# A change to a kernel

A Trainium2 kernel in Tile for eight cores. Each change is traced through the code before it is run; then its result is given, and at the end why.

## The inputs

From the reference program:

~~~python
kernel_name = 'mk_adj_ffn_d1_adj_r2_e188a3'
~~~

The reference program's inputs, by name, type and shape, before any split over the cores:

~~~text
x: bfloat16 [3327, 128]
adj: bfloat16 [3327, 3327]
L0_gnn_gat_W: bfloat16 [3, 128, 128]
L0_gnn_gat_a: bfloat16 [3, 256, 1]
L0_gnn_edge_Wih: bfloat16 [384, 128]
L0_gnn_edge_Whh: bfloat16 [384, 128]
L0_gnn_edge_bih: bfloat16 [384]
L0_gnn_edge_bhh: bfloat16 [384]
L0_gnn_node_Wih: bfloat16 [384, 128]
L0_gnn_node_Whh: bfloat16 [384, 128]
L0_gnn_node_bih: bfloat16 [384]
L0_gnn_node_bhh: bfloat16 [384]
L0_ffn_gamma: bfloat16 [128]
L0_ffn_beta: bfloat16 [128]
L0_ffn_Wr: bfloat16 [128, 8]
L0_ffn_br: bfloat16 [8]
L0_ffn_W1: bfloat16 [8, 128, 256]
L0_ffn_b1: bfloat16 [8, 256]
L0_ffn_W2: bfloat16 [8, 256, 128]
L0_ffn_b2: bfloat16 [8, 128]
~~~

## The kernel

This version passes the check below. Parts that the changes do not touch are left out, as marked.

~~~python
import concourse.bass as bass
from concourse import mybir
from concourse.masks import make_identity
from contextlib import ExitStack
F32 = mybir.dt.float32
BF = mybir.dt.bfloat16
FP = mybir.dt.float16
I32 = mybir.dt.int32
AF = mybir.ActivationFunctionType
ALU = mybir.AluOpType
AX = mybir.AxisListType
N = 3327
R = 416
DUP = 2912
T = 26
PR = 104
G4 = 4
D = 128
Q = 32
W = 80.0
S0 = 5.0
MAGIC = 12582912.0
EPS = 1e-5
def input_shard_spec():
    return {}
def general(tc, ins, out):
# ... lines 27 to 29 left out
    NT, C, NP = 26, 128, 3328
    with ExitStack() as ctx:
        sb = ctx.enter_context(tc.tile_pool(name="gsb", bufs=1))
        ps = ctx.enter_context(tc.tile_pool(name="gps", bufs=1, space=bass.MemoryType.PSUM))
        dr = ctx.enter_context(tc.tile_pool(name="gdr", bufs=1, space=bass.MemoryType.DRAM))
        def T_(shape, dt, name):
            return sb.tile(shape, dt, name="g_" + name)
        idf = T_([128, 128], F32, "idf")
        make_identity(nc, idf[:])
        idb = T_([128, 128], BF, "idb")
        nc.vector.tensor_copy(out=idb[:], in_=idf[:])
        NI = T_([128, 128], BF, "NI")
# ... lines 42 to 44 left out
        pA = ps.tile([128, 512], F32, name="g_pA")
        pB = ps.tile([128, 512], F32, name="g_pB")
        pC = ps.tile([128, 512], F32, name="g_pC")
        pD = ps.tile([128, 512], F32, name="g_pD")
# ... lines 49 to 62 left out
        def transpose(dst, src, rows=128):
            m = src.shape[1]
            nc.tensor.transpose(pA[0:m, 0:rows], src, idf[0:rows, 0:rows])
            nc.vector.tensor_copy(out=dst, in_=pA[0:m, 0:rows])
# ... lines 67 to 78 left out
        WT = T_([128, 3, 128], F32, "WT")
# ... lines 80 to 90 left out
        smT = T_([128, 36], F32, "smT")
# ... lines 92 to 137 left out
        E6 = dr.tile([6, NP], F32, name="g_E6")
        Ar = T_([128, NP], BF, "Ar")
        AT = T_([128, NT, 128], F32, "AT")
        PT = T_([128, NT, 128], F32, "PT")
        MT = T_([128, NT, 128], F32, "MT")
# ... lines 143 to 147 left out
        def load_rows(i):
            r0 = nc.s_assert_within(i * 128 - (i + 7) // 32, 0, N - 128)
            nc.gpsimd.dma_start(out=Ar[:, 0:N], in_=adj[bass.ds(r0, 128), :])
            w = Ar[:, bass.ds(r0, 128)]
            nc.vector.tensor_tensor(out=w, in0=w, in1=NI[:], op=ALU.mult)
            for t in range(NT):
                pt = (pA, pB)[t % 2][:].bitcast(BF)[:, 0:128]
                nc.tensor.transpose(pt, Ar[:, t * 128:(t + 1) * 128], idb[:])
                nc.vector.tensor_copy(out=AT[:, t, :], in_=pt)
            return r0
# ... lines 158 to 187 left out
        xnT = T_([128, 128], F32, "xnT")
# ... lines 189 to 198 left out
        def gru(k, sup, first):
# ... lines 200 to 217 left out
            if first:
                nc.vector.tensor_tensor(out=so[:], in0=gr[:, 2, :], in1=gr[:, 3, :], op=ALU.add)
            else:
                nc.vector.tensor_tensor(out=so[:], in0=so[:], in1=gr[:, 2, :], op=ALU.add)
                nc.vector.tensor_tensor(out=so[:], in0=so[:], in1=gr[:, 3, :], op=ALU.add)
        with tc.For_i(0, NT, 1) as i:
# ... lines 224 to 229 left out
            for t in range(NT):
                nc.tensor.matmul(pC[:, 0:128], lhsT=h[:, t, :], rhs=AT[:, t, :], start=(t == 0), stop=(t == NT - 1))
            nc.vector.tensor_copy(out=sT[0][:], in_=pC[:, 0:128])
            nc.vector.tensor_scalar(out=mp[:], in0=Ar[:], scalar1=0.0, scalar2=None, op0=ALU.is_gt)
            nc.vector.tensor_scalar(out=mm[:], in0=Ar[:], scalar1=0.0, scalar2=None, op0=ALU.is_lt)
            nc.vector.tensor_scalar(out=nb[:], in0=Ar[:], scalar1=0.0, scalar2=-9e15, op0=ALU.is_equal, op1=ALU.mult)
            for k in range(3):
                for s in range(2):
                    nc.gpsimd.dma_start(out=eb[:, s, :], in_=E6[3 * s + k:3 * s + k + 1, :].to_broadcast([128, NP]))
                nc.vector.tensor_tensor(out=att, in0=eb[:, 0, :], in1=mp[:], op=ALU.mult)
                nc.vector.tensor_tensor(out=tm, in0=eb[:, 1, :], in1=mm[:], op=ALU.mult)
# ... lines 241 to 243 left out
                nc.vector.tensor_scalar(out=att, in0=att, scalar1=mx[:], scalar2=None, op0=ALU.subtract)
                nc.scalar.activation(out=tm, in_=att, func=AF.Exp)
                nc.vector.tensor_reduce(out=sm1[:], in_=tm, axis=AX.X, op=ALU.add)
                nc.vector.reciprocal(out=sm1[:], in_=sm1[:])
# ... lines 248 to 269 left out
            nc.tensor.transpose(pA[:, 0:128], xn[:], idf[:])
            nc.vector.tensor_scalar(out=xnT[:], in0=pA[:, 0:128], scalar1=smT[:, 12:13], scalar2=smT[:, 13:14],
                                    op0=ALU.mult, op1=ALU.add)
            nc.vector.tensor_copy(out=xnb[:], in_=xnT[:])
            nc.tensor.matmul(pD[:, 256:264], lhsT=xnT[:], rhs=Wrf[:], start=True, stop=False)
            nc.tensor.matmul(pD[:, 256:264], lhsT=ones[:], rhs=br[:], start=False, stop=True)
            nc.vector.tensor_copy(out=lg[:], in_=pD[:, 256:264])
# ... lines 277 to 279 left out
            nc.vector.tensor_scalar(out=lg[:], in0=lg[:], scalar1=2.0, scalar2=ts[:], op0=ALU.mult, op1=ALU.subtract)
            nc.scalar.activation(out=wf[:], in_=lg[:], func=AF.Tanh, scale=0.5)
            nc.vector.tensor_scalar(out=wf[:], in0=wf[:], scalar1=0.5, scalar2=0.5, op0=ALU.mult, op1=ALU.add)
            nc.vector.tensor_tensor(out=wf[:], in0=wf[:], in1=mk[:], op=ALU.mult)
            for q in range(8):
                for c in range(2):
                    pt = (pA, pB)[c][:, 0:128]
                    nc.tensor.matmul(pt, lhsT=W1[:, q, c * 128:(c + 1) * 128], rhs=xnb[:], start=True, stop=True)
                    nc.scalar.activation(out=gl[:, c, :], in_=pt, func=AF.Gelu,
                                         bias=smT[:, 14 + 2 * q + c:15 + 2 * q + c])
                for c in range(2):
                    nc.tensor.matmul(pC[:, 0:128], lhsT=gl[:, c, :], rhs=W2[:, q, c, :], start=(c == 0), stop=False)
# ... lines 292 to 296 left out
def kernel(tc, ins, outs):
# ... lines 298 to 302 left out
    with ctx:
        dr = ctx.enter_context(tc.tile_pool(name="dr", bufs=1, space=bass.MemoryType.DRAM))
        sb = ctx.enter_context(tc.tile_pool(name="sb", bufs=1))
        wk = ctx.enter_context(tc.tile_pool(name="wk", bufs=2))
        def T_(shape, dt, name):
            return sb.tile(shape, dt, name=name)
        def row0(pid):
            return nc.s_assert_within(pid * R - (pid + 1) // 8, 0, N - R)
# ... lines 311 to 315 left out
        A = [T_([PR, 3328], BF, f"A{g}") for g in range(G4)]
# ... lines 317 to 323 left out
        nc.vector.memset(warm[:], 0.0)
        pid_s = nc.sync.partition_id()
        r0s = row0(pid_s)
        pid_v = nc.vector.partition_id()
# ... lines 328 to 330 left out
        for g in range(3):
            nc.vector.memset(A[g][:, DUP:DUP + 1], 0.0)
        nc.sync.dma_start(out=xo[:], in_=x[bass.ds(r0s, R), :].rearrange("(g p) d -> p g d", g=G4))
        def load_rows(g):
            nc.sync.dma_start(out=A[g][:, 0:DUP], in_=rows[:, g, 0:DUP])
            nc.sync.dma_start(out=A[g][:, DUP + 1:3328], in_=rows[:, g, DUP:3327])
        for g in range(3):
            load_rows(g)
        ones = T_([128, 1], BF, "ones")
        nc.gpsimd.memset(ones[:], 1.0)
        idb = T_([128, 128], BF, "idb")
        make_identity(nc, idb[:])
        idh = T_([128, 128], FP, "idh")
        nc.gpsimd.tensor_copy(out=idh[:], in_=idb[:])
        avg = T_([128, 128], F32, "avg")
        nc.gpsimd.memset(avg[:], 1.0 / 128)
        NI = T_([PR, PR], BF, "NI")
# ... lines 348 to 355 left out
        nc.gpsimd.iota(x7[:, 0, :, :], pattern=[[0, 3], [-1, Q]], base=int(S0), channel_multiplier=0,
                       allow_small_or_imprecise_dtypes=True)
        nc.gpsimd.affine_select(out=x7[:, 0, :, :], in_=x7[:, 0, :, :], compare_op=ALU.is_ge, fill=0.0, base=-6,
                                pattern=[[0, 3], [0, Q]], channel_multiplier=1)
        nc.gpsimd.affine_select(out=x7[:], in_=x7[:], compare_op=ALU.not_equal, fill=1.0, base=0,
                                pattern=[[-3, 2], [-1, 3], [0, Q]], channel_multiplier=1)
        x8 = T_([7, 99], BF, "x8")
        nc.gpsimd.tensor_copy(out=x8[:, 0:96], in_=x7[:, 0, :, :].rearrange("k h q -> k (h q)"))
        nc.gpsimd.tensor_copy(out=x8[:, 96:99], in_=x7[:, 1, :, 0])
        FT = T_([96, R], BF, "FT")
# ... lines 366 to 369 left out
        nc.vector.memset(dm1[:], 1.0)
        nc.scalar.activation(out=dmy[:, 0:1], in_=dm1[:], func=AF.Exp)
        AT = T_([128, T, R], BF, "AT")
        P = T_([128, T, R], BF, "P")
        h = T_([128, T, D], FP, "h")
        hown = T_([PR, G4, D], FP, "hown")
        hT = T_([128, R], FP, "hT")
        dn = T_([PR, G4], F32, "dn")
        pb = ctx.enter_context(tc.tile_pool(name="pb", bufs=1, space=bass.MemoryType.PSUM))
        B = [pb.tile([128, 512], F32, name=f"B{i}") for i in range(8)]
        turn = {"tp": 0, "mp": 0, "xe": 0}
        rings = {"tp": (0, 1, 2, 3), "mp": (5, 6), "xe": (7, 3, 5, 6, 4)}
        def bank(ring, dt):
            k = rings[ring][turn[ring] % len(rings[ring])]
            turn[ring] += 1
            return B[k][:] if dt == F32 else B[k][:].bitcast(dt)
        def tpt(dt=BF):
            return bank("tp", dt)
        def mpt():
            return bank("mp", F32)
        def xet(dt=F32):
            return bank("xe", dt)
        def fill(n, k, w=256):
            for _ in range(n):
                nc.tensor.matmul(B[k][:, 0:w], lhsT=warm[:, 0:128], rhs=warm[:, 0:w], start=True, stop=True)
        def ln_aggr(st, np_, nt, name):
            mv = sb.tile([np_, nt, 2], F32, name="mv_" + name)
            for g in range(nt):
                nc.vector.bn_aggr(out=mv[:, g, :], in_=st[:, g, :])
            return mv
        def rsqrt_steps(var, np_, nt, scale, eps, name):
            v = sb.tile([np_, nt], F32, name="v_" + name)
            ih = sb.tile([np_, nt], I32, name="ih_" + name)
            y = sb.tile([np_, nt], F32, name="y_" + name)
            a = sb.tile([np_, nt], F32, name="a_" + name)
            t = sb.tile([np_, nt], F32, name="t_" + name)
# ... lines 406 to 425 left out
        aT = T_([128, 6], BF, "aT")
        fill(8, 4)
        pt = tpt()
        for i in range(3):
            nc.tensor.transpose(pt[:, i * 128:(i + 1) * 128], Wg[:, i, :], idb[:])
        nc.tensor.transpose(pt[:, 384:390], sma[:], idb[0:6, 0:6])
        nc.scalar.copy(out=WgT[:], in_=pt[:, 0:384].rearrange("p (i m) -> p i m", i=3))
        nc.scalar.copy(out=aT[:], in_=pt[:, 384:390])
        fill(4, 4)
        vp = mpt()
        for i in range(3):
            nc.tensor.matmul(vp[:, i:i + 1], lhsT=WgT[:, i, :], rhs=aT[:, 2 * i:2 * i + 1], start=True, stop=True)
        vf = T_([128, 3], F32, "vf")
        nc.scalar.copy(out=vf[:], in_=vp[:, 0:3])
        pt = tpt()
        for g in range(G4):
            nc.tensor.transpose(pt[:, g * PR:(g + 1) * PR], xo[:, g, :], idb[0:PR, 0:PR])
        xoT = T_([128, G4, PR], BF, "xoT")
        nc.scalar.copy(out=xoT[:], in_=pt[:, 0:R].rearrange("p (g i) -> p g i", g=G4))
        vm = mpt()
        fill(2, 4)
        nc.tensor.matmul(vm[:, 0:3], lhsT=avg[:], rhs=vf[:], start=True, stop=True)
        fill(7, 4)
        BLK = ((0, 9), (9, 9), (18, 8))
        def win(g):
            w = A[g][:, bass.ds(pid_v * R + g * PR, PR)]
            nc.vector.tensor_tensor(out=w, in0=w, in1=NI[:], op=ALU.mult)
        ptv = {}
        def trans(g, b):
            t0, n = BLK[b]
            av = A[g][:].rearrange("r (j t) -> r t j", t=T)
            pv = tpt()[:, 0:n * PR].rearrange("p (k i) -> p k i", i=PR)
            for k in range(n):
                nc.tensor.transpose(pv[:, k, :], av[:, t0 + k, :], idb[0:PR, 0:PR])
            ptv[g, b] = pv
        def evac(g, b, eng):
            t0, n = BLK[b]
            dst = AT[:, t0:t0 + n, g * PR:(g + 1) * PR]
            if eng is nc.scalar:
                nc.scalar.copy(out=dst, in_=ptv.pop((g, b)))
            else:
                nc.vector.tensor_copy(out=dst, in_=ptv.pop((g, b)))
        def mask(g, b):
            t0, n = BLK[b]
            gs = slice(g * PR, (g + 1) * PR)
            nc.vector.tensor_scalar(out=P[:, t0:t0 + n, gs], in0=AT[:, t0:t0 + n, gs], scalar1=0.0, scalar2=None,
                                    op0=ALU.is_gt)
        sto = T_([PR, G4, 6], F32, "sto")
# ... lines 474 to 506 left out
        us = T_([PR, G4, 6], F32, "us")
        nc.scalar.copy(out=us[:], in_=up[0:PR, 0:24].rearrange("p (g k) -> p g k", k=6))
        evac(0, 0, nc.scalar)
        trans(0, 1)
        trans(0, 2)
        fill(2, 4)
        u = T_([PR, G4, 3], F32, "u")
        nc.vector.tensor_tensor(out=u[:], in0=us[:, :, 0:3], in1=us[:, :, 3:6], op=ALU.add)
        nc.vector.tensor_tensor(out=u[:], in0=u[:], in1=rstdo[:].unsqueeze(2).to_broadcast([PR, G4, 3]), op=ALU.mult)
        nc.vector.tensor_tensor(out=pk1[:, :, 9], in0=rstdo[:], in1=pk1[:, :, 8], op=ALU.subtract)
        nc.vector.tensor_copy(out=pk1[:, :, 0:3], in_=u[:])
# ... lines 518 to 534 left out
        def logits(g):
            gs = slice(g * PR, (g + 1) * PR)
            for t in range(T):
                c = t % 4
                nc.tensor.matmul(eps_[32 * c:32 * c + 32, gs], lhsT=u32[:, t, :], rhs=P[:, t, gs], start=(t < 4),
                                 stop=(t >= T - 4))
        def es_copy(lo, hi):
            nc.scalar.copy(out=es[:, lo:hi], in_=eps_[:, lo:hi])
        def logits2(g, e2):
            gs = slice(g * PR, (g + 1) * PR)
            nc.tensor.matmul(e2[0:PR, 3 * g:3 * g + 3], lhsT=es[:, gs], rhs=sel[:], start=True, stop=True)
        def mid1():
            evac(0, 2, nc.scalar)
        mid1()
        scr = dr.tile([16, T * 10], BF, name="scr")
        nc.sync.dma_start(out=scr[:].rearrange("a f -> (a f)").rearrange("(g p k) -> p g k", g=G4, k=10), in_=pk1[:])
        ua = T_([128, T, 10], BF, "ua")
        uf = ua[:].rearrange("p t k -> p (t k)")
# ... lines 553 to 568 left out
        mask(0, 2)
        fill(5, 4)
        evac(1, 2, nc.vector)
        nc.vector.memset(xsb[0:1, 0:1, 0:1], 0.0)
        nc.vector.memset(xsb[96:128, 25:26, 127:128], 0.0)
        nc.sync.dma_start(out=xsb[0:112], in_=x[0:2912, :].rearrange("(p t) d -> p t d", t=T))
        nc.sync.dma_start(out=xsb[112:128], in_=x[2911:3327, :].rearrange("(p t) d -> p t d", t=T))
        wraw = {}
        for nm in ("edge_Wih", "edge_Whh", "node_Wih", "node_Whh"):
            w = T_([128, 3, 128], BF, "raw_" + nm)
            nc.sync.dma_start(out=w[:], in_=ins[pre + nm].rearrange("(c n) k -> n c k", c=3))
            wraw[nm] = w
        for k, nm in enumerate(("edge_bih", "edge_bhh", "node_bih", "node_bhh")):
            nc.sync.dma_start(out=sm[3 * k:3 * k + 3, :], in_=ins[pre + nm].rearrange("(c n) -> c n", c=3))
        nc.sync.dma_start(out=sm[12:13, :], in_=ins["L0_ffn_gamma"].rearrange("(o d) -> o d", o=1))
        nc.sync.dma_start(out=sm[13:14, :], in_=ins["L0_ffn_beta"].rearrange("(o d) -> o d", o=1))
        nc.sync.dma_start(out=sm[14:30, :], in_=ins["L0_ffn_b1"].rearrange("e (c p) -> (e c) p", c=2))
        win(2)
        mask(1, 0)
# ... lines 588 to 592 left out
        mask(1, 1)
        fill(4, 4)
        evac(2, 2, nc.vector)
        win(3)
# ... lines 597 to 626 left out
        def norm(t, eng):
            if eng is nc.scalar:
                nc.scalar.activation(out=h[:, t, :], in_=xsb[:, t, :], func=AF.Identity, bias=nmr[:, t:t + 1],
                                     scale=rstd[:, t:t + 1])
            else:
                eng.tensor_scalar(out=h[:, t, :], in0=xsb[:, t, :], scalar1=mean[:, t:t + 1],
                                  scalar2=rstd[:, t:t + 1], op0=ALU.subtract, op1=ALU.mult)
# ... lines 634 to 636 left out
        def ah(lo, hi):
            for t in range(lo, hi):
                nc.tensor.matmul(nsp[:, 0:R], lhsT=h[:, t, :], rhs=AT[:, t, :], start=(t == 0), stop=(t == T - 1))
        ah(0, 4)
        e = T_([PR, G4, 3], F32, "e")
# ... lines 642 to 651 left out
        nc.vector.tensor_copy(out=pk[:, :, 0:3], in_=sM[:])
        nc.scalar.activation(out=pk[:, :, 3:6], in_=fr[:], func=AF.Exp)
        for t in range(14, 18):
            norm(t, nc.gpsimd)
# ... lines 656 to 663 left out
        nc.vector.memset(W1[0:1, 0:1, 0:1], 0.0)
        nc.sync.dma_start(out=W1[:], in_=ins["L0_ffn_W1"].rearrange("e d h -> d e h"))
        nc.sync.dma_start(out=W2[:], in_=ins["L0_ffn_W2"].rearrange("e (c p) d -> p e c d", c=2))
        nc.sync.dma_start(out=b2[:], in_=ins["L0_ffn_b2"][:, :])
        nc.sync.dma_start(out=Wr[:], in_=ins["L0_ffn_Wr"][:, :])
        nc.sync.dma_start(out=br[:], in_=ins["L0_ffn_br"].rearrange("(o e) -> o e", o=1))
        nc.sync.dma_start(out=xq[:], in_=x[bass.ds(r0s, R), :].rearrange("(p g) d -> p g d", g=G4))
        nc.sync.dma_start(out=dnb[:], in_=adj[:, :].flatten()[bass.ds(r0s * (N + 1), R, N + 1)].rearrange(
            "(p g) -> p g", g=G4))
        for t in range(18, T):
            norm(t, nc.gpsimd)
        smT = T_([128, 30], F32, "smT")
        wT = {}
        def wprep(nm):
            pt = tpt()
            for c in range(3):
                nc.tensor.transpose(pt[:, c * 128:(c + 1) * 128], wraw[nm][:, c, :], idb[:])
            w = T_([128, 3, 128], BF, "T_" + nm)
            nc.scalar.copy(out=w[:], in_=pt[:, 0:384].rearrange("p (c n) -> p c n", c=3))
            wT[nm] = w
        wprep("node_Wih")
        wprep("edge_Whh")
        wprep("node_Whh")
        wprep("edge_Wih")
        fill(4, 4)
        pt = tpt()
        nc.tensor.transpose(pt[:, 0:30], sm[:], idb[0:30, 0:30])
        nc.scalar.copy(out=smT[:], in_=pt[:, 0:30])
        bsum = T_([128, 2, 3], F32, "bsum")
        bh = T_([128, 2, 3], F32, "bh")
        bq = T_([128, 2], F32, "bq")
        nc.gpsimd.tensor_tensor(out=bsum[:, 0, :], in0=smT[:, 0:3], in1=smT[:, 3:6], op=ALU.add)
        nc.gpsimd.tensor_tensor(out=bsum[:, 1, :], in0=smT[:, 6:9], in1=smT[:, 9:12], op=ALU.add)
        nc.gpsimd.tensor_scalar(out=bh[:], in0=bsum[:], scalar1=0.5, scalar2=None, op0=ALU.mult)
        nc.gpsimd.tensor_scalar(out=bq[:, 0:1], in0=smT[:, 5:6], scalar1=0.5, scalar2=None, op0=ALU.mult)
        nc.gpsimd.tensor_scalar(out=bq[:, 1:2], in0=smT[:, 11:12], scalar1=0.5, scalar2=None, op0=ALU.mult)
        nc.gpsimd.tensor_copy(out=dn[:], in_=dnb[:])
        Wc = T_([128, 3, 384], FP, "Wc")
        hns = [T_([128, R], (F32, FP)[k], f"hn{k}") for k in range(2)]
        whalf = T_([128, 128], BF, "whalf")
        bnn = T_([128, 1], F32, "bnn")
        half = T_([128, 1], F32, "half")
        def wc_part(i):
            cp = tpt(F32)
            nc.tensor.matmul(cp[:, 0:384], lhsT=WgT[:, i, :], rhs=wT["node_Wih"][:].rearrange("m c n -> m (c n)"),
                             start=True, stop=True)
            nc.scalar.mul(out=Wc[:, i, :], in_=cp[:, 0:384], mul=1.0 / 3)
        def hn_part(k):
            ps = tpt(F32)
            nm = ("edge_Whh", "node_Whh")[k]
            nc.tensor.matmul(ps[:, 0:R], lhsT=wT[nm][:, 2, :], rhs=hT[:], start=True, stop=True)
            nc.scalar.activation(out=hns[k][:], in_=ps[:, 0:R], func=AF.Identity, bias=bq[:, k:k + 1], scale=0.5)
        def own_part():
            pt = tpt(FP)
            for g in range(G4):
                nc.tensor.transpose(pt[:, g * PR:(g + 1) * PR], hown[:, g, :], idh[0:PR, 0:PR])
            nc.scalar.copy(out=hT[:], in_=pt[:, 0:R])
        for g in range(G4):
            nc.scalar.activation(out=hown[:, g, :], in_=xo[:, g, :], func=AF.Identity, bias=nmo[:, g:g + 1],
                                 scale=rstdo[:, g:g + 1])
        Wrg = T_([128, 8], F32, "Wrg")
# ... lines 725 to 727 left out
        def router_const():
            nc.gpsimd.tensor_scalar(out=whalf[:], in0=wT["node_Whh"][:, 2, :], scalar1=0.5, scalar2=0.0, op0=ALU.mult,
                                    op1=ALU.add)
            nc.gpsimd.tensor_tensor(out=bnn[:], in0=smT[:, 8:9], in1=bq[:, 1:2], op=ALU.add)
            nc.gpsimd.memset(half[:], 0.5)
            nc.gpsimd.tensor_scalar(out=Wrg[:], in0=Wr[:], scalar1=smT[:, 12:13], scalar2=None, op0=ALU.mult)
            nc.gpsimd.tensor_copy(out=Wrh[:, 0:8], in_=Wrg[:])
            nc.gpsimd.tensor_tensor(out=Wrh[:, 8:16], in0=Wrg[:], in1=Wrh[:, 0:8], op=ALU.subtract)
            nc.gpsimd.tensor_copy(out=bt[:], in_=smT[:, 13:14])
            ps = tpt(F32)
            nc.tensor.matmul(ps[0:PR, 0:8], lhsT=bt[:].to_broadcast([128, PR]), rhs=Wr[:], start=True, stop=False)
            nc.tensor.matmul(ps[0:PR, 0:8], lhsT=ones1[:, 0:PR], rhs=br[:], start=False, stop=True)
            nc.scalar.copy(out=cbc[:], in_=ps[0:PR, 0:8])
        Gt = T_([128, T, 96], BF, "Gt")
        sp = [B[4], B[3]]
        rings["tp"] = (0, 1, 2)
        GB = ((0, 5), (5, 5), (10, 4), (14, 4), (18, 4), (22, 4))
        xps = {}
        def expand(b):
            t0, n = GB[b]
            xp = mpt()
            xpv = xp[:, 0:99 * n].rearrange("p (k c) -> p k c", c=99)
            for k in range(n):
                nc.tensor.matmul(xpv[:, k, :], lhsT=ev[:, t0 + k, :], rhs=x8[:], start=True, stop=True)
            gs_ = wk.tile([128, 5, 3], F32, name="gs_")
            nc.vector.tensor_copy(out=gs_[:, 0:n, :], in_=xpv[:, :, 96:99])
            nc.vector.scalar_tensor_tensor(
                out=Gt[:, t0:t0 + n, :].rearrange("p k (h q) -> p k h q", q=Q),
                in0=xpv[:, :, 0:96].rearrange("p k (h q) -> p k h q", q=Q), scalar=0.0,
                in1=gs_[:, 0:n, :].unsqueeze(3).to_broadcast([128, n, 3, Q]), op0=ALU.is_equal, op1=ALU.mult)
        def S_mm(gg, t0, n):
            for t in range(t0, t0 + n):
                for g in gg:
                    nc.tensor.matmul(sp[g // 2][0:PR, g % 2 * 96:(g % 2 + 1) * 96], lhsT=P[:, t, g * PR:(g + 1) * PR],
                                     rhs=Gt[:, t, :], start=(t == 0 and g == gg[0]), stop=(t == T - 1),
                                     skip_group_check=True)
# ... lines 764 to 785 left out
        GT = T_([96, T, 128], BF, "GT")
        i1b = iot1[0:PR].unsqueeze(1).to_broadcast([PR, 6, Q])
        def softmax_half(b):
            S = sp[b][0:PR, 0:192].rearrange("p (a q) -> p a q", q=Q)
            tq = wk.tile([PR, 6, Q], F32, name="tq")
            nc.vector.scalar_tensor_tensor(out=tq[:], in0=S, scalar=0.0, in1=i1b, op0=ALU.is_gt, op1=ALU.mult)
            qs = wk.tile([PR, 6], F32, name="qs")
            nc.vector.tensor_reduce(out=qs[:], in_=tq[:], axis=AX.X, op=ALU.max)
            nc.vector.tensor_tensor(out=tq[:], in0=tq[:], in1=qs[:].unsqueeze(2).to_broadcast([PR, 6, Q]),
                                    op=ALU.subtract)
            ee = wk.tile([PR, 6, Q], F32, name="ee")
            nc.scalar.activation(out=ee[:], in_=tq[:], func=AF.Exp, scale=W)
            nc.vector.tensor_tensor(out=tq[:], in0=ee[:], in1=S, op=ALU.mult)
            den = wk.tile([PR, 6], F32, name="den")
# ... lines 800 to 802 left out
            Fr = wk.tile([PR, 6, Q], BF, name="Fr")
            nc.vector.tensor_tensor(out=Fr[:], in0=ee[:], in1=den[:].unsqueeze(2).to_broadcast([PR, 6, Q]),
                                    op=ALU.mult)
            return Fr
        def softmax_out(b, Fr):
            pt = tpt()
            for g in range(2):
                nc.tensor.transpose(pt[0:96, g * PR:(g + 1) * PR],
                                    Fr[:, 3 * g:3 * g + 3, :].rearrange("p h q -> p (h q)"), idb[0:PR, 0:PR])
            dst = FT[:, 2 * PR * b:2 * PR * (b + 1)]
            (nc.vector.tensor_copy if b else nc.scalar.copy)(out=dst, in_=pt[0:96, 0:2 * PR])
        def gt_part(t0, eng):
            n = min(8, T - t0)
            pt = tpt()
            for k in range(n):
                nc.tensor.transpose(pt[0:96, k * 128:(k + 1) * 128], Gt[:, t0 + k, :], idb[:])
            (nc.scalar.copy if eng is nc.scalar else nc.vector.tensor_copy)(
                out=GT[:, t0:t0 + n, :], in_=pt[0:96, 0:n * 128].rearrange("q (k j) -> q k j", j=128))
        Fr0 = softmax_half(0)
# ... lines 822 to 835 left out
        ah(18, 22)
        nsT = T_([128, R], FP, "nsT")
        sw = T_([PR, G4 * 3], F32, "sw")
        wv = T_([PR, G4 * 3], BF, "wv")
# ... lines 840 to 846 left out
        def gate(ps, c, wh, xs, with_h):
            mm = [(wh[:, c, :], hT)] if with_h else []
            mm += [(wx(c), xx) for wx, xx in xs]
            for j, (l, r) in enumerate(mm):
                nc.tensor.matmul(ps[:, 0:R], lhsT=l, rhs=r[:], start=(j == 0), stop=(j == len(mm) - 1))
        xs_e = [(lambda c: wT["edge_Wih"][:, c, :], nsT)]
        er = T_([128, R], FP, "er")
        ez = T_([128, R], FP, "ez")
        en = T_([128, R], F32, "en")
        en2 = T_([128, R], F32, "en2")
        enb = T_([128, R], FP, "enb")
        def edge_part(k):
            if k == 0:
                nc.scalar.copy(out=nsT[:], in_=nsp[:, 0:R])
            elif k == 1:
                ps = B[0]
                gate(ps, 0, wT["edge_Whh"], xs_e, True)
                nc.scalar.activation(out=er[:], in_=ps[:, 0:R], func=AF.Tanh, bias=bh[:, 0, 0:1], scale=0.5)
                nc.gpsimd.tensor_scalar(out=er[:], in0=er[:], scalar1=1.0, scalar2=1.0, op0=ALU.mult, op1=ALU.add)
                nc.gpsimd.tensor_tensor(out=en2[:], in0=er[:], in1=hns[0][:], op=ALU.mult)
            elif k == 2:
                ps = B[1]
                gate(ps, 2, wT["edge_Whh"], xs_e, False)
                nc.scalar.activation(out=en[:], in_=ps[:, 0:R], func=AF.Identity, bias=smT[:, 2:3])
                nc.gpsimd.tensor_tensor(out=en[:], in0=en[:], in1=en2[:], op=ALU.add)
            elif k == 3:
                ps = B[2]
                gate(ps, 1, wT["edge_Whh"], xs_e, True)
                nc.scalar.activation(out=ez[:], in_=ps[:, 0:R], func=AF.Tanh, bias=bh[:, 0, 1:2], scale=0.5)
                nc.gpsimd.tensor_scalar(out=ez[:], in0=ez[:], scalar1=0.5, scalar2=0.5, op0=ALU.mult, op1=ALU.add)
        def negatives(lo, hi):
            for k in range(lo, hi, 2):
                nc.gpsimd.tensor_scalar(out=P[:, k:k + 2, PR:R], in0=AT[:, k:k + 2, PR:R], scalar1=0.0, scalar2=None,
                                        op0=ALU.min)
        def bad_sum(lo, hi):
            for t in range(lo, hi):
                if t < T:
                    nc.tensor.matmul(B[0][0:1, 0:R - PR], lhsT=ones[:], rhs=P[:, t, PR:R], start=(t == 0),
                                     stop=False, skip_group_check=True)
                else:
                    t -= T
                    nc.tensor.matmul(B[0][0:1, 0:256], lhsT=ones[0:PR], rhs=A[0][:, t * 256:(t + 1) * 256],
                                     start=False, stop=False, skip_group_check=True)
        eap = ctx.enter_context(tc.tile_pool(name="eap", bufs=10))
        acc = B[0:3]
        negs = iter(range(0, T, 2))
        def negative(n=1):
            for _ in range(n):
                k = next(negs, None)
                if k is not None:
                    negatives(k, k + 2)
# ... lines 898 to 900 left out
        def e_trio(t):
            Es = []
            for i in range(3):
                E = xet()
# ... lines 905 to 907 left out
            for i in (1, 0, 2):
                EA = eap.tile([128, R], FP, name="EA")
                if i == 1 and t % 4 != 3:
                    nc.vector.tensor_tensor(out=EA[:], in0=Es[i][:, 0:R], in1=AT[:, t, :], op=ALU.mult)
                else:
                    Eb = eap.tile([128, R], BF, name="Eb")
                    nc.scalar.copy(out=Eb[:], in_=Es[i][:, 0:R])
                    nc.vector.tensor_tensor(out=EA[:], in0=Eb[:], in1=AT[:, t, :], op=ALU.mult)
                EAs[t, i] = EA
        LA = 2
        ed = T_([128, R], FP, "ed")
        eo = T_([128, R], FP, "eo")
        for t in range(T + LA):
            if t < T:
# ... lines 922 to 930 left out
            if t >= LA:
                for i in range(3):
                    nc.tensor.matmul(acc[i][:, 0:R], lhsT=h[:, t - LA, :], rhs=EAs.pop((t - LA, i))[:],
                                     start=(t == LA), stop=(t == T + LA - 1))
            if t == 13:
                nc.scalar.activation(out=enb[:], in_=en[:], func=AF.Tanh)
            if t == 15:
                nc.gpsimd.tensor_tensor(out=ed[:], in0=hT[:], in1=enb[:], op=ALU.subtract)
# ... lines 939 to 941 left out
                negative()
        negative(13)
        oT = [T_([128, R], FP, f"oT{i}") for i in range(3)]
        nc.scalar.copy(out=oT[0][:], in_=acc[0][:, 0:R])
        nc.vector.tensor_copy(out=oT[1][:], in_=acc[1][:, 0:R])
        nc.scalar.copy(out=oT[2][:], in_=acc[2][:, 0:R])
        xs_n = [(lambda c, i=i: Wc[:, i, c * 128:(c + 1) * 128], oT[i]) for i in range(3)]
        nr = T_([128, R], FP, "nr")
        nz = T_([128, R], FP, "nz")
        nn = T_([128, R], F32, "nn")
        nb = T_([128, R], FP, "nb")
        nd = T_([128, R], FP, "nd")
        so = T_([128, R], FP, "so")
        zc = T_([128, R], FP, "zc")
        zh = T_([128, R], FP, "zh")
        pr, pz, pn = xet(), xet(), xet()
        parts = ((pr, 0, wT["node_Whh"][:, 0, :]), (pz, 1, wT["node_Whh"][:, 1, :]), (pn, 2, whalf[:]))
        for ps, c, w in parts:
            nc.tensor.matmul(ps[:, 0:R], lhsT=w, rhs=hT[:], start=True, stop=False)
            for i in range(3):
                nc.tensor.matmul(ps[:, 0:R], lhsT=Wc[:, i, c * 128:(c + 1) * 128], rhs=oT[i][:], start=False,
                                 stop=(i == 2))
        nc.scalar.activation(out=nr[:], in_=pr[:, 0:R], func=AF.Tanh, bias=bh[:, 1, 0:1], scale=0.5)
        nc.scalar.activation(out=nz[:], in_=pz[:, 0:R], func=AF.Tanh, bias=bh[:, 1, 1:2], scale=0.5)
        nc.vector.tensor_tensor(out=nd[:], in0=nr[:], in1=hns[1][:], op=ALU.mult)
        nc.vector.tensor_scalar(out=zh[:], in0=nz[:], scalar1=0.5, scalar2=0.5, op0=ALU.mult, op1=ALU.add)
        nc.vector.tensor_tensor(out=nn[:], in0=pn[:, 0:R], in1=nd[:], op=ALU.add)
        nc.scalar.activation(out=zc[:], in_=nz[:], func=AF.Identity, scale=-0.5, bias=half[:])
        nc.scalar.activation(out=nb[:], in_=nn[:], func=AF.Tanh, bias=bnn[:])
        nc.scalar.activation(out=dmy[:, 1:2], in_=nb[0:1, 0:1], func=AF.Gelu)
        nc.vector.tensor_tensor(out=zh[:], in0=zh[:], in1=hT[:], op=ALU.mult)
        nc.vector.tensor_tensor(out=zh[:], in0=zh[:], in1=eo[:], op=ALU.add)
        nc.vector.tensor_tensor(out=so[:], in0=nb[:], in1=zc[:], op=ALU.mult)
        nc.vector.tensor_tensor(out=so[:], in0=so[:], in1=zh[:], op=ALU.add)
        bad_sum(0, 12)
        pt = xet(FP)
        sov = so[:].rearrange("d (p g) -> d g p", g=G4)
        for g in range(G4):
            nc.tensor.transpose(pt[0:PR, g * 128:(g + 1) * 128], sov[:, g, :], idh[:])
        bad_sum(12, 13 + T)
        nc.tensor.matmul(B[0][0:1, 0:12], lhsT=ones[0:PR], rhs=wv[:], start=False, stop=True, skip_group_check=True)
        bad = T_([1, 8], F32, "bad")
        bada = T_([1, 8, 8], F32, "bada")
        badj = T_([1, R - PR], F32, "badj")
        nc.vector.memset(bad[:], 0.0)
        fill(3, 1, 512)
        x2 = T_([PR, G4, D], F32, "x2")
        st2 = T_([PR, G4, 6], F32, "st2")
        for g in range(G4):
            nc.vector.scalar_tensor_tensor(out=x2[:, g, :], in0=pt[0:PR, g * 128:(g + 1) * 128],
                                           scalar=dn[:, g:g + 1], in1=xq[:, g, :], op0=ALU.mult, op1=ALU.add)
        for g in range(G4):
            nc.vector.bn_stats(out=st2[:, g, :], in_=x2[:, g, :])
        mv2 = ln_aggr(st2, PR, G4, "2")
        for rs2 in rsqrt_steps(mv2[:, :, 1], PR, G4, 1.0 + EPS, EPS * EPS, "2"):
            pass
        xnh = T_([PR, G4, D], FP, "xnh")
        nmr2 = T_([PR, G4], F32, "nmr2")
        nc.vector.scalar_tensor_tensor(out=nmr2[:], in0=mv2[:, :, 0], scalar=-1.0, in1=rs2[:], op0=ALU.mult,
                                       op1=ALU.mult)
        pt = xet(FP)
        for g in range(G4):
            if g % 2 == 0:
                nc.vector.tensor_scalar(out=xnh[:, g, :], in0=x2[:, g, :], scalar1=mv2[:, g, 0:1],
                                        scalar2=rs2[:, g:g + 1], op0=ALU.subtract, op1=ALU.mult)
            else:
                nc.scalar.activation(out=xnh[:, g, :], in_=x2[:, g, :], func=AF.Identity, bias=nmr2[:, g:g + 1],
                                     scale=rs2[:, g:g + 1])
            nc.tensor.transpose(pt[:, g * PR:(g + 1) * PR], xnh[:, g, :], idh[0:PR, 0:PR])
            fill(1, 1)
        xnT = T_([128, R], BF, "xnT")
        xhT = T_([128, R], FP, "xhT")
        nc.vector.tensor_scalar(out=xnT[:, 0:2 * PR], in0=pt[:, 0:2 * PR], scalar1=smT[:, 12:13],
                                scalar2=smT[:, 13:14], op0=ALU.mult, op1=ALU.add)
        nc.scalar.activation(out=xnT[:, 2 * PR:R], in_=pt[:, 2 * PR:R], func=AF.Identity, bias=smT[:, 13:14],
                             scale=smT[:, 12:13])
        nc.scalar.activation(out=badj[:], in_=B[0][0:1, 0:R - PR], func=AF.Copy, accum_out=bad[:, 0:1])
        with tc.collective(replica_groups=[list(range(8))], shared_outs=[bada[:]], sems=1) as cc:
            (recv,) = cc.sems
            inc = cc.remote_dma_broadcast_einops(bada[:], bad[:], remote_sem=recv, repeat="R p f -> S p R f")
            cc.wait_inc(recv, inc, acquire=[bada[:]])
        nc.vector.tensor_copy(out=xhT[:], in_=pt[:, 0:R])
        g1s = {}
        def up_proj(j):
            e_, c = divmod(j, 2)
            ps = xet()
            nc.tensor.matmul(ps[:, 0:R], lhsT=W1[:, e_, c * 128:(c + 1) * 128], rhs=xnT[:], start=True, stop=True)
            g1 = P[:, j, :]
            nc.scalar.activation(out=g1, in_=ps[:, 0:R], func=AF.Gelu, bias=smT[:, 14 + j:15 + j])
            g1s[j] = g1
        rings["xe"] = (7, 5, 6, 4)
        turn["xe"] = 0
        for j in range(4):
            up_proj(j)
        lp = acc[1]
        for g in range(G4):
            nc.tensor.matmul(lp[0:PR, 16 * g:16 * g + 16], lhsT=xhT[:, g * PR:(g + 1) * PR], rhs=Wrh[:], start=True,
                             stop=True)
        lg = T_([PR, G4, 8], F32, "lg")
        lpv = lp[0:PR, 0:64].rearrange("p (g k) -> p g k", k=16)
        nc.vector.tensor_tensor(out=lg[:], in0=lpv[:, :, 0:8], in1=cbc[:].unsqueeze(1).to_broadcast([PR, G4, 8]),
                                op=ALU.add)
        nc.vector.tensor_tensor(out=lg[:], in0=lpv[:, :, 8:16], in1=lg[:], op=ALU.add)
        top = T_([PR, G4, 8], F32, "top")
        for g in range(G4):
            nc.vector.max(out=top[:, g, :], in_=lg[:, g, :])
        tsum = T_([PR, G4], F32, "tsum")
        nc.vector.tensor_tensor(out=tsum[:], in0=top[:, :, 0], in1=top[:, :, 1], op=ALU.add)
        msk = T_([PR, G4, 8], F32, "msk")
        nc.vector.tensor_tensor(out=msk[:], in0=lg[:], in1=top[:, :, 1:2].to_broadcast([PR, G4, 8]), op=ALU.is_ge)
        dl = T_([PR, G4, 8], F32, "dl")
        nc.vector.scalar_tensor_tensor(out=dl[:], in0=lg[:], scalar=2.0,
                                       in1=tsum[:].unsqueeze(2).to_broadcast([PR, G4, 8]), op0=ALU.mult,
                                       op1=ALU.subtract)
        nc.scalar.activation(out=dl[:], in_=dl[:], func=AF.Tanh, scale=0.5)
        nc.vector.tensor_scalar(out=dl[:], in0=dl[:], scalar1=0.5, scalar2=0.5, op0=ALU.mult, op1=ALU.add)
        wf = T_([PR, G4, 8], F32, "wf")
        wfb = T_([PR, G4, 8], BF, "wfb")
        nc.vector.tensor_tensor(out=wfb[:], in0=dl[:], in1=msk[:], op=ALU.mult)
        nc.vector.tensor_tensor(out=wf[:], in0=dl[:], in1=msk[:], op=ALU.mult)
        y = [acc[2][0:PR, (g % 2) * D:(g % 2 + 1) * D] if g < 2 else B[3][0:PR, (g % 2) * D:(g % 2 + 1) * D]
             for g in range(G4)]
        yv = [bk[0:PR, 0:2 * D].rearrange("p (g d) -> p g d", g=2) for bk in (acc[2], B[3])]
        ye = {0: acc[0], 1: acc[1]}
        def down(j):
            e_, c = divmod(j, 2)
            for g in range(G4):
                nc.tensor.matmul(ye[e_][0:PR, g * D:(g + 1) * D], lhsT=g1s[j][:, g * PR:(g + 1) * PR],
                                 rhs=W2[:, e_, c, :], start=(c == 0 and g == 0), stop=(c == 1 and g == G4 - 1),
                                 skip_group_check=True)
        def add(e_, gg):
            for g in gg:
                nc.vector.scalar_tensor_tensor(out=x2[:, g, :], in0=ye[e_][0:PR, g * D:(g + 1) * D],
                                               scalar=wf[:, g, e_:e_ + 1], in1=x2[:, g, :], op0=ALU.mult, op1=ALU.add)
        wpss = {}
        def spread(k, bk):
            wpss[k] = bk[:].bitcast(BF)
            for c in range(2):
                for g in range(G4):
                    o = c * R + g * PR
                    nc.tensor.transpose(wpss[k][:, o:o + PR],
                                        wfb[:, g, 2 * k + c:2 * k + c + 1].to_broadcast([PR, 128]), idb[0:PR, 0:PR])
        def spread_out(k):
            nc.vector.tensor_copy(out=AT[:, 16 + 2 * k:18 + 2 * k, :],
                                  in_=wpss[k][:, 0:2 * R].rearrange("p (c i) -> p c i", c=2))
        def weigh(j):
            eng = nc.gpsimd if j < 8 else nc.vector
            eng.tensor_tensor(out=AT[:, j, :], in0=g1s[j], in1=AT[:, 16 + j // 2, :], op=ALU.mult)
        def down_w(j):
            for g in range(G4):
                nc.tensor.matmul(y[g], lhsT=AT[:, j, g * PR:(g + 1) * PR], rhs=W2[:, j // 2, j % 2, :],
                                 start=False, stop=(j == 15), skip_group_check=True)
        up_proj(4)
        down(0)
        up_proj(5)
        down(1)
        up_proj(6)
        down(2)
        up_proj(7)
        down(3)
        up_proj(8)
        wT8 = T_([8, R], BF, "wT8")
        spread(1, B[3])
        pt = acc[2][:].bitcast(BF)
        for g in range(G4):
            nc.tensor.transpose(pt[0:8, g * PR:(g + 1) * PR], wfb[:, g, :], idb[0:PR, 0:PR])
        add(0, (0, 1))
        spread_out(1)
        for j in range(4, 8):
            weigh(j)
        add(0, (2, 3))
        nc.scalar.copy(out=wT8[:], in_=pt[0:8, 0:R])
        up_proj(9)
        up_proj(10)
        spread(2, B[3])
        add(1, (0, 1))
        spread_out(2)
        up_proj(11)
        up_proj(12)
        for g in range(G4):
            nc.tensor.matmul(y[g], lhsT=wT8[:, g * PR:(g + 1) * PR], rhs=b2[:], start=(g % 2 == 0),
                             stop=False, skip_group_check=True)
        spread(3, acc[0])
        weigh(8)
        weigh(9)
        spread_out(3)
        add(1, (2, 3))
        down_w(4)
        up_proj(13)
        down_w(8)
        up_proj(14)
        down_w(5)
        down_w(9)
        weigh(10)
        weigh(11)
        weigh(12)
        up_proj(15)
        down_w(6)
        down_w(10)
        down_w(11)
        weigh(13)
        weigh(14)
        weigh(15)
        down_w(7)
        for j in range(12, 16):
            down_w(j)
        res = [T_([PR, 2, D], BF, f"res{b}") for b in range(2)]
        for b in range(2):
            nc.vector.tensor_tensor(out=res[b][:], in0=yv[b], in1=x2[:, 2 * b:2 * b + 2, :],
                                    op=ALU.add)
        fm = T_([1, 1], F32, "fm")
        fi = T_([1, 1], I32, "fi")
        nc.vector.tensor_reduce(out=fm[:], in_=bada[:], axis=AX.XY, op=ALU.add)
        nc.vector.tensor_scalar(out=fi[:], in0=fm[:], scalar1=0.0, scalar2=None, op0=ALU.is_lt)
        order.close()
        every = [T_([PR, 8, 2 * D], BF, f"every{b}") for b in range(2)]
        with tc.collective(replica_groups=[list(range(8))], shared_outs=[every[0][:], every[1][:]], sems=2) as cc:
            incs = [cc.remote_dma_broadcast_einops(every[b][:], res[b][:].rearrange("p g d -> p (g d)"),
                                                   remote_sem=cc.sems[b], repeat="R p f -> S p R f")
                    for b in range(2)]
            for b in range(2):
                cc.wait_inc(cc.sems[b], incs[b], acquire=[every[b][:]])
        for b in range(2):
            o = out[0:7 * R, :].rearrange("(r p g) d -> p r g d", p=PR, g=G4)
            nc.sync.dma_start(out=o[:, :, 2 * b:2 * b + 2, :],
                              in_=every[b][:, 0:7, :].rearrange("p r (g d) -> p r g d", g=2))
            o = out[2915:3327, :].rearrange("(p g) d -> p g d", g=G4)
            nc.scalar.dma_start(out=o[:, 2 * b:2 * b + 2, :],
                                in_=every[b][1:PR, 7, :].rearrange("p (g d) -> p g d", g=2))
        nc.scalar.dma_start(out=out[2912:2913, :], in_=every[0][0:1, 7, D:2 * D])
        nc.scalar.dma_start(out=out[2913:2915, :].rearrange("(o g) d -> o (g d)", o=1), in_=every[1][0:1, 7, :])
        flag = nc.values_load(fi[0:1, 0:1], min_val=0, max_val=1 << 20)
    with tc.If(flag > 0, preferred_fallthrough_block=False):
        general(tc, ins, out)
~~~

## The check

Each version is built for the chip and then run in the instruction-level simulator with its race detector on. The run must end, and the outputs must be finite and agree with the reference within bounds. A version can fail by a data race, a semaphore race, a deadlock, NaN or inf, wrong values, a read of memory that it has not written, or a refusal by the build. The simulator fills memory that was never written with NaN and refuses most reads of bytes that still belong to an earlier tile. Tile gives a tile its slot at its first write; tiles of one tag take their slots in the order in which the code first writes them, while other ready work may be reordered; a deadlock over slots is found when the kernel is built. The race detector takes semaphore waits and drains, with what follows from them, as order. Queue order serves between TensorE's matmuls and transposes, except in the row-tile case below; on another engine it does not order a compute instruction's write after an earlier compute instruction's read, whatever the distance. It also counts as data races, when nothing orders them, two engines on one PSUM bank and 32-partition quadrant, reads included; two matmuls from different row tiles of one tiling mode into one bank and quadrant; and two Pool instructions in which different Q7 cores both read or both write the same 16 partitions, the cores being counted from each operand's start partition. A wait on an engine's compute instruction covers its earlier compute instructions. Most reads of SBUF or PSUM bytes last written under another tensor's name are refused, padding included.

## Change 1, to the kernel above

~~~diff
--- before.py
+++ after.py
@@ -984,7 +984,7 @@
         bada = T_([1, 8, 8], F32, "bada")
         badj = T_([1, R - PR], F32, "badj")
         nc.vector.memset(bad[:], 0.0)
-        fill(3, 1, 512)
+        fill(1, 1)
         x2 = T_([PR, G4, D], F32, "x2")
         st2 = T_([PR, G4, 6], F32, "st2")
         for g in range(G4):
@@ -999,7 +999,7 @@
         nmr2 = T_([PR, G4], F32, "nmr2")
         nc.vector.scalar_tensor_tensor(out=nmr2[:], in0=mv2[:, :, 0], scalar=-1.0, in1=rs2[:], op0=ALU.mult,
                                        op1=ALU.mult)
-        pt = xet(FP)
+        pts = [xet(FP), xet(FP)]
         for g in range(G4):
             if g % 2 == 0:
                 nc.vector.tensor_scalar(out=xnh[:, g, :], in0=x2[:, g, :], scalar1=mv2[:, g, 0:1],
@@ -1007,14 +1007,17 @@
             else:
                 nc.scalar.activation(out=xnh[:, g, :], in_=x2[:, g, :], func=AF.Identity, bias=nmr2[:, g:g + 1],
                                      scale=rs2[:, g:g + 1])
-            nc.tensor.transpose(pt[:, g * PR:(g + 1) * PR], xnh[:, g, :], idh[0:PR, 0:PR])
+        for g in range(G4):
+            nc.tensor.transpose(pts[g // 2][:, g % 2 * PR:(g % 2 + 1) * PR], xnh[:, g, :], idh[0:PR, 0:PR])
             fill(1, 1)
         xnT = T_([128, R], BF, "xnT")
         xhT = T_([128, R], FP, "xhT")
-        nc.vector.tensor_scalar(out=xnT[:, 0:2 * PR], in0=pt[:, 0:2 * PR], scalar1=smT[:, 12:13],
+        nc.vector.tensor_scalar(out=xnT[:, 0:2 * PR], in0=pts[0][:, 0:2 * PR], scalar1=smT[:, 12:13],
                                 scalar2=smT[:, 13:14], op0=ALU.mult, op1=ALU.add)
-        nc.scalar.activation(out=xnT[:, 2 * PR:R], in_=pt[:, 2 * PR:R], func=AF.Identity, bias=smT[:, 13:14],
+        nc.scalar.activation(out=xnT[:, 2 * PR:R], in_=pts[1][:, 0:2 * PR], func=AF.Identity, bias=smT[:, 13:14],
                              scale=smT[:, 12:13])
+        for b in range(2):
+            nc.vector.tensor_copy(out=xhT[:, b * 2 * PR:(b + 1) * 2 * PR], in_=pts[b][:, 0:2 * PR])
         nc.scalar.activation(out=badj[:], in_=B[0][0:1, 0:R - PR], func=AF.Copy, accum_out=bad[:, 0:1])
         with tc.collective(replica_groups=[list(range(8))], shared_outs=[bada[:]], sems=1) as cc:
             (recv,) = cc.sems
@@ -1059,9 +1062,9 @@
         wfb = T_([PR, G4, 8], BF, "wfb")
         nc.vector.tensor_tensor(out=wfb[:], in0=dl[:], in1=msk[:], op=ALU.mult)
         nc.vector.tensor_tensor(out=wf[:], in0=dl[:], in1=msk[:], op=ALU.mult)
-        y = [acc[2][0:PR, (g % 2) * D:(g % 2 + 1) * D] if g < 2 else B[3][0:PR, (g % 2) * D:(g % 2 + 1) * D]
+        y = [acc[2][0:PR, (g % 2) * D:(g % 2 + 1) * D] if g < 2 else acc[0][0:PR, (g % 2) * D:(g % 2 + 1) * D]
              for g in range(G4)]
-        yv = [bk[0:PR, 0:2 * D].rearrange("p (g d) -> p g d", g=2) for bk in (acc[2], B[3])]
+        yv = [bk[0:PR, 0:2 * D].rearrange("p (g d) -> p g d", g=2) for bk in (acc[2], acc[0])]
         ye = {0: acc[0], 1: acc[1]}
         def down(j):
             e_, c = divmod(j, 2)
@@ -1101,16 +1104,18 @@
         down(3)
         up_proj(8)
         wT8 = T_([8, R], BF, "wT8")
+        pt = acc[2][:].bitcast(BF)
+        for g in range(G4):
+            nc.tensor.transpose(pt[0:8, g * PR:(g + 1) * PR], wfb[:, g, :], idb[0:PR, 0:PR])
         spread(1, B[3])
-        pt = acc[2][:].bitcast(BF)
-        for g in range(G4):
-            nc.tensor.transpose(pt[0:8, g * PR:(g + 1) * PR], wfb[:, g, :], idb[0:PR, 0:PR])
-        add(0, (0, 1))
+        nc.vector.tensor_copy(out=wT8[:], in_=pt[0:8, 0:R])
+        for e_ in (6, 7):
+            nc.sync.dma_start(out=AT[:, 16 + e_, :], in_=wT8[e_:e_ + 1, :].unsqueeze(1).to_broadcast([1, 128, R]))
+        add(0, (0,))
         spread_out(1)
         for j in range(4, 8):
             weigh(j)
-        add(0, (2, 3))
-        nc.scalar.copy(out=wT8[:], in_=pt[0:8, 0:R])
+        add(0, (1, 2, 3))
         up_proj(9)
         up_proj(10)
         spread(2, B[3])
@@ -1121,10 +1126,8 @@
         for g in range(G4):
             nc.tensor.matmul(y[g], lhsT=wT8[:, g * PR:(g + 1) * PR], rhs=b2[:], start=(g % 2 == 0),
                              stop=False, skip_group_check=True)
-        spread(3, acc[0])
         weigh(8)
         weigh(9)
-        spread_out(3)
         add(1, (2, 3))
         down_w(4)
         up_proj(13)
@@ -1142,9 +1145,11 @@
         weigh(13)
         weigh(14)
         weigh(15)
+        down_w(12)
+        down_w(13)
         down_w(7)
-        for j in range(12, 16):
-            down_w(j)
+        down_w(14)
+        down_w(15)
         res = [T_([PR, 2, D], BF, f"res{b}") for b in range(2)]
         for b in range(2):
             nc.vector.tensor_tensor(out=res[b][:], in0=yv[b], in1=x2[:, 2 * b:2 * b + 2, :],
~~~

### Trace

1. The hunks in order.
 - a: `fill(3, 1, 512)` becomes `fill(1, 1)`, bank B[1].
 - b: `pt = xet(FP)` becomes `pts = [xet(FP), xet(FP)]`, one more turn of ring "xe".
 - c: transposes of `xnh` go to `pts[g // 2]`, two groups to a bank, in a loop of their own. `xnT` reads `pts[0]` and `pts[1]`. Two vector copies fill the halves of `xhT` before `badj`.
 - d: `y[2]`, `y[3]` and `yv[1]` move from B[3] to `acc[0]` (B[0]).
 - e: the `wfb` transposes into `acc[2]` precede `spread(1, B[3])`. `wT8` is copied by vector, and two sync DMAs write `AT[:, 22, :]` and `AT[:, 23, :]`. The `add(0, ...)` calls are regrouped.
 - f: `spread(3, acc[0])` and `spread_out(3)` go.
 - g: the tail `down_w` order becomes 12, 13, 7, 14, 15.

2. Banks of hunk b. The ring is `(3, 4, 5, 6, 7)` from trip 2 on, with the turn set back to 0 there. The body of `e_trio` is partly left out; its printed `for i in range(3): E = xet()` takes three turns per trip. If nothing else takes a turn, trips 2 to 25 use turns 0 to 71, `pr, pz, pn` take 72 to 74 (B[5], B[6], B[7]), the `so` transposes take 75 (B[3]), and `pts` takes 76 and 77 (B[4], B[5]). B[5] held `pr`, already read by the `nr` activation. Then `rings["xe"] = (7, 5, 6, 4)` and turn 0: `up_proj(0)` takes B[7], `up_proj(1)` B[5], `up_proj(2)` B[6]. Tile makes `up_proj(1)`, and `up_proj(3)` in B[4], wait for the readers of `pts`. No conflict among these.

3. Halves of hunk c. For g=0 the output is `pts[0][:, 0:104]`, g=1 `pts[0][:, 104:208]`, g=2 `pts[1][:, 0:104]`, g=3 `pts[1][:, 104:208]`. The copies put them into `xhT[:, 0:208]` and `xhT[:, 208:416]`. These indices agree with the old layout, so at this point `xhT` is right.

4. Does anything else still use the old name `pt`? Hunk c ends at `(recv,) = cc.sems`, new line 1023, and the next hunk begins at new line 1062. After the collective stands the unaltered line `nc.vector.tensor_copy(out=xhT[:], in_=pt[:, 0:R])`. It is not among the removed lines; the offset between old and new numbers stays 3 from the end of hunk c to the next header (1059 to 1062). It therefore still runs, later in program order on the same tile, and Tile orders it after the new copies.

5. What is `pt` there? The assignment at `pts` no longer rebinds it. The last binding is the earlier `pt = xet(FP)` that received `nc.tensor.transpose(pt[0:PR, g * 128:(g + 1) * 128], sov[:, g, :], idh[:])`. So `xhT` is overwritten by that bank: partitions 0 to 103, columns 0 to 415, hold `so` laid out as node by feature, not the normalised feature by node. The source is legal and of matching shape [128, 416], so the build has nothing to object to.

6. What lies in partitions 104 to 127? The `so` transposes write only `0:PR` = 0 to 103. Turn 75 reuses the bank of turn 70, five back, whatever the starting offset, provided no unseen take comes between. Turn 70 is `E` number 1 of t=25, read over all 128 partitions by `in0=Es[i][:, 0:R]`. So those bytes are written, under the same name of the bank, in 1664 bytes, of which the copy reads 832. Neither a never-written read nor another tensor's name arises.

7. Those bytes are fp32 words now read as fp16. Each of 24 × 208 = 4992 words gives a high half and a low half. The high half has an all-ones fp16 exponent only for huge numbers. The low half consists of mantissa bits. E looks like a product of `GT` (BF) and `FT` (BF), although its matmul is in the left-out lines; two 8-bit significands give 16 bits, so bits 8 to 14 of the word can be set. The fp16 exponent is bits 10 to 14, all ones in roughly one word of 32. Where E is dense, about 150 words per core decode as inf or NaN. Is E dense? `softmax_half` scales by `W` = 80 per bin, so bins are 80 log units wide and ordinary logits mostly share one; many products are then nonzero.

8. Consequence. `lhsT=xhT[:, g * PR:(g + 1) * PR]` with `rhs=Wrh[:]` contracts over all 128 partitions. An inf or NaN in partitions 104 to 127 makes a node's logits non-finite. `msk`, `tsum` and `dl` follow, and `wfb = dl * msk` keeps NaN even where the mask is 0. From `wf` it reaches `x2`, `res` and the output. Without such a word the router weights are finite but come from wrong features, so the expert mix is wrong. Either way the result cannot hold.

9. The rest, briefly. Hunk d: `add(0, (0,))` and `add(0, (1, 2, 3))` read all of `acc[0]` before the b2 matmuls with `start=(g % 2 == 0)` rewrite it; g=2 starts in B[0], g=0 in B[2], and g=3 finds clear bits in disjoint columns. The Trainium skill's PSUM page states that a start clears its bank's bits, and no other group is open there.

10. Hunk e: `pt` in `acc[2]` is copied to `wT8` before the b2 matmuls touch that bank, and Tile orders that. Each DMA reads row 6 or 7 of `wT8`, 416 elements 128 times, into 128 partitions. The Trainium skill's DMA page allows a source to repeat. Output [128, 416] and input [1, 128, 416] have equal counts; the Trainium skill does not say whether the builder objects to the extra unit dimension, and no verdict is drawn from it. `weigh(12)` to `weigh(15)` read slots 22 and 23, which these DMAs write, so f removes nothing needed.

11. Hunk g: `down_w(15)` remains the last, with `stop=(j == 15)`. Each `down_w(j)` follows its `weigh(j)`. Hunk a only removes filler matmuls on B[1], whose accumulator was already copied to `oT[1]`.

12. Weighing. The certain fault is the surviving copy of `pt` into `xhT`. It damages the router on every schedule. Fp16 readings of fp32 mantissas in partitions 104 to 127 very likely bring inf or NaN, met before the comparison of values; finite wrong values are the second likelihood. The forecast is a failure by NaN or inf.

Verdict before the run: it produces NaN or inf (chance of passing: 3 in 100).

### Result

The version produced NaN or inf.

~~~text
concourse.bass_interp.WorkerFailure: Worker process crashed during simulation: 1 (exit code 1), 2 (exit code 1), 3 (exit code 1), 4 (exit code 1), 5 (exit code 1), 6 (exit code 1), 7 (exit code 1), 8 (exit code 1)
Worker 1 raised bass_rust.NonfiniteError: B3_202 has 4 nan elements, 0.007512019230769231%
(The other workers' errors are in this exception's `raised`, and on stderr.)
~~~

## Trying a fix

Steps 4 and 5 found this fault: the surviving copy of `pt` into `xhT`. Worker 1's `B3_202` is likely step 2's bank B[3]; 4 nan elements at 0.007512 percent make a read of 53248, exactly the copy's 128 by 416.

~~~diff
--- before.py
+++ after.py
@@ -1024,5 +1024,4 @@
             inc = cc.remote_dma_broadcast_einops(bada[:], bad[:], remote_sem=recv, repeat="R p f -> S p R f")
             cc.wait_inc(recv, inc, acquire=[bada[:]])
-        nc.vector.tensor_copy(out=xhT[:], in_=pt[:, 0:R])
         g1s = {}
         def up_proj(j):
~~~

Without the stale copy, `xhT` keeps the two halves taken from `pts`, which cover all 416 columns and 128 partitions. The later use of `pt` follows its own rebinding to `acc[2]`. No space or semaphore count is added. The remaining risk is what the first stop hid: the broadcast DMAs into `AT[:, 22, :]` and `AT[:, 23, :]`, and `y[2]`, `y[3]` in B[0]. Both look ordered and complete, so a pass is likely. Chance of passing: 90 in 100.

The patched version passed the check.

The pass confirms that deleting the copy cures the fault: the half copies from `pts` stay the last writers of `xhT`, and nothing of the change's purpose is given up. The forecast's worry about the `AT` broadcast DMAs and about `y[2]` and `y[3]` in B[0] did not come true in the simulator, though neither hunk was tested alone; the patched version was not run on a chip.

## Why change 1 failed

The deciding rule is from the code: a Python name keeps its last binding. In the original kernel this line was sound because `pt = xet(FP)` was rebound just before and the `xnh` transposes wrote all 128 partitions of `pt[:, 0:R]`.

On a chip the harm is real by the printed code (not run): the stale copy overwrites `xhT`, and `lp` takes router logits from `so` and leftovers instead of normalised features.

The trace in hindsight. The forecast before the run was right, and by the real cause. Steps 4 and 5 decided it and hold; step 6's count of turns led to the right bank.

Step 7 rested on left-out lines and a guess: "about 150 words per core" held only where E is dense. The message counts 4 NaN elements, so that estimate is not borne out; it does not say whether E is sparse or its low bits are uneven. Steps 2 and 6 assumed that `e_trio` takes only its printed turns, which the bank name supports. Step 8's path through the logits was not reached: the message already stops at the bank. Step 10's doubt about `unsqueeze(1)` closes for the build, since the version was simulated, and the patched version passed with those DMAs in place. No second fault showed.

To carry over. When a change renames a variable, search for every later use of the old name, beyond the edited hunks too, and check which earlier value it then means. Where the variable holds a rotating PSUM bank, check also which partitions that bank's last writer filled.
